# A change to a kernel

A Trainium2 kernel in raw Bass. Each change is traced through the code before it is run; then its result is given, and at the end why.

## The inputs

From the reference program:

~~~python
kernel_name = 'mk_decoder_postln_d1_seqx_r8_180b69'
~~~

The reference program's inputs, by name, type and shape:

~~~text
x: float32 [4, 256, 256]
ctx_2048: float32 [4, 256, 256]
L0_attn_W_K: float32 [16, 128, 256]
L0_attn_W_Q: float32 [16, 128, 256]
L0_attn_W_V: float32 [16, 128, 256]
L0_attn_W_O: float32 [256, 2048]
L0_xattn_q_w: float32 [256, 256]
L0_xattn_q_b: float32 [256]
L0_xattn_k_w: float32 [256, 256]
L0_xattn_k_b: float32 [256]
L0_xattn_v_w: float32 [256, 256]
L0_xattn_v_b: float32 [256]
L0_xattn_k_img_w: float32 [256, 256]
L0_xattn_k_img_b: float32 [256]
L0_xattn_v_img_w: float32 [256, 256]
L0_xattn_v_img_b: float32 [256]
L0_xattn_o_w: float32 [256, 256]
L0_xattn_o_b: float32 [256]
L0_xattn_norm_q_w: float32 [256]
L0_xattn_norm_k_w: float32 [256]
L0_xattn_norm_k_img_w: float32 [256]
L0_ffn_gate_w: float32 [256, 8]
L0_ffn_gate_b: float32 [8]
L0_ffn_w1: float32 [8, 256, 1024]
L0_ffn_b1: float32 [8, 1024]
L0_ffn_w2: float32 [8, 1024, 256]
L0_ffn_b2: float32 [8, 256]
~~~

## The kernel

This version passes the check below. Parts that the changes do not touch are left out, as marked.

~~~python
import concourse.bass as bass
from concourse import mybir
from contextlib import ExitStack
def build_decoder_layer(nc, xT_d, x_d, w_attn_d, ctxT_d, w_x_d, qb_d, kb_d, vb_d, ob_d, nq_d, nk_d,
                        gate_w_d, gate_b_d, w1_d, b1_d, w2_d, b2_d, xs_d, ys_d, out_d):
    f32 = mybir.dt.float32
    f32r = mybir.dt.float32r
    bf16 = mybir.dt.bfloat16
    u32 = mybir.dt.uint32
    i32 = mybir.dt.int32
    ALU = mybir.AluOpType
    ACT = mybir.ActivationFunctionType
    AX = mybir.AxisListType
    P = 128
    D = 256
    W = D + 2
    DC = D // P
    B = x_d.shape[1] // 2
    TT = x_d.shape[1]
    N = TT * P
    S = N // B
    PAIRS = w_attn_d.shape[0]
    H = 2 * PAIRS
    DH = P
    STEPS = H * B
    XH = 16
    XD = D // XH
    ITEMS = XH * B
    E = w1_d.shape[0]
    F = w1_d.shape[3]
    FC = F // P
    SCALE = float(DH) ** -0.5
    XSCALE = float(XD) ** -0.5
    MASKED = 1e10 * SCALE
    LN_EPS = 1e-5
    RMS_EPS = 1e-6
    PART = 512
    BIG = 3.0e38
    RSQRT_SEED = 1597463007.0
    AWAY = 4.0 * E * N
    CAP = N
    EARLY = 2
    ZROWS = N // 2
    ZFILLS = E * CAP // ZROWS
    ctx = ExitStack()
    with ctx:
        def sem(name):
            return ctx.enter_context(nc.semaphore(name))
        def sb(stack, name, shape, dt=f32):
            return stack.enter_context(nc.sbuf_tensor(name, shape, dt))
        acc_rows = sb(ctx, "acc", [P, TT, W])
        acc = acc_rows[:, :, 0:D]
        ident = sb(ctx, "ident", [P, P])
        stats = sb(ctx, "stats", [P, TT, 6])
        mv = sb(ctx, "mv", [P, TT, 2])
        rstd = sb(ctx, "rstd", [P, TT])
# ... lines 57 to 93 left out
        before = sb(ctx, "before", [P, P], bf16)
# ... lines 95 to 100 left out
        w_lh = sb(ctx, "w_lh", [P, TT, 2])
# ... lines 102 to 123 left out
        QT = [sb(s1, f"QT{i}", [P, N]) for i in range(2)]
        KT = [sb(s1, f"KT{i}", [P, N]) for i in range(2)]
        V = sb(s1, "V", [P, TT, 2 * DH])
        Sm = [sb(s1, f"Sm{i}", [P, 384]) for i in range(2)]
        Pr = [sb(s1, f"Pr{i}", [P, 384]) for i in range(2)]
        PT = [sb(s1, f"PT{i}", [P, 384]) for i in range(2)]
# ... lines 130 to 141 left out
        QS = [sb(s2, f"QS{i}", [P, XH // 2, S], f32r) for i in range(3)]
# ... lines 143 to 153 left out
        XK = [XK0, XK1, XK2]
# ... lines 155 to 173 left out
        ys = sb(s3, "ys", [P, D])
        y_hi = sb(s3, "y_hi", [P, TT, D])
        w2_hi, w2_lo = (w2_hi0, w2_hi1), (w2_lo0, w2_lo1)
        s3.close()
        bank = [ctx.enter_context(nc.psum_tensor(f"bank{i}", [P, 512], f32)) for i in range(8)]
# ... lines 179 to 182 left out
        ps_o = bank[6]
        ps_z = bank[7]
        ps_stack = bank[0:2]
        ps_xt = bank[6:8]
        ps_pv = bank[4]
        ps_m = bank[4]
        ps_zt = bank[5]
        ps_rank = bank[2]
        ps_gate = bank[3]
        ps_h = (bank[0], bank[1], bank[6], bank[7])
        names = """x_in00 x_in01 x_in1 acc_in wqk_in0 wqk_in1 wv_in wo_in misc_in
            x0_written slots_zeroed x_hi_act w_hi_act
            zeroed ident_ready mask_ready x_split wqk_hi_ready wqk_split wv_hi_ready wv_split wo_hi_ready wo_split
            qk_done qk_evac v_done v_evac s_done s_masked exp_done rinv_ready p_norm pt_done pt_evac
            pv_done zhi_ready zlo_ready o_done o_added chain
            x1_ready xt_done xt_evac
            xk_done xv_done k_ready k_ss v_ready q_done q_ready q_ss
            pool_step krs_ready stats_ready rstd_ready weights_ready ln_stats ln_rstd qrs_ready kst_ready qst_ready stk_done stk_evac_act stk_evac_dve const_ready padded v_ones
            xs_done xmax_ready xm_done xm_evac xm_in xst_done xexp_done xpv_done z_evac zt_done z_ready zb_done xz_evac
            xo_done xbias_ready xo_added ln_sums
            x2_ready x2t_done x2t_evac g_in g_done sub_ready gexp_done sel_ready rank_done slots_ready cum_ready
            xs_written xgs_in w_in0 w_in1 b2_in xg_in xgt_done xgt_ready h_done h_gelu h_hi_ready h_split w2_hi_ready w2_split y_done y_evac y_stored token_ready rows_ready
            ylo_in yhi_in0 yhi_in1 yhi_in2 yhi_in3 yhi_in4 yhi_in5 yhi_in6 yhi_in7 var_ready root_ready factors_ready out_ready out_written""".split()
        s = {n: sem(n) for n in names}
        block = ctx.enter_context(nc.Block())
        def pairs_loop(eng, body):
            body(0, first_pair=True)
            with eng.Fori(1, PAIRS - 1) as p:
                body(p)
            body(PAIRS - 1, last_pair=True)
        y_pairs = ys_d[2:2 * N + 2, :].rearrange("(t p k) d -> p t k d", p=P, k=2)
        ROUNDS = [(0, TT - 4), (TT - 4, TT - 2), (TT - 2, TT)]
        H_PARTS = (0, 3, 6)
        NP = len(H_PARTS)
        STACK_AT = ((), (7, 8, 9, 10, 11, 12, 13, 14), (0, 1, 3, 5, 7, 9, 11, 13), (0, 1, 3, 4, 6, 7, 9, 10))
        XO_AT = (44, 47, 49, 51, 64, 65, 81, 82)
        LAG = 9
        UNIT = 4
        ZUNIT = 8
        GROUP = 4
        STEPS_X = XO_AT[-2]
        LAST_ORDER = ((0, 0), (0, 1), (1, 0), (1, 1), (0, 2), (0, 3), (1, 2), (1, 3))
        def is_last(p):
            return isinstance(p, int) and p == PAIRS - 1
        def head_of(p, st):
            return LAST_ORDER[st] if is_last(p) else (st // B, st % B)
        def o_order(p, st, first_pair):
            if st < 3:
                return [] if first_pair else [(p - 1, 2 + 2 * st), (p - 1, 3 + 2 * st)]
            if is_last(p):
                return [(p, 0), (p, 1)] if st == 5 else [(p, 2), (p, 3)] if st == 6 else []
            return [(p, 0), (p, 1)] if st == 7 else []
        def z_needed(p, t):
            return 8 * p + (3, 4, 7, 8)[t // 2] if is_last(p) else 8 * p + 5 + t // 2
# ... lines 237 to 248 left out
        def head_rows(h):
            return slice(h % 2 * 4 * XD, (h % 2 + 1) * 4 * XD)
        @block.sync
        def _(sp):
# ... lines 253 to 259 left out
            sp.dma_start(w_raw[:, 3, :], w_attn_d[0, :, 3, :]).then_inc(s["wo_in"], 16)
            sp.dma_start(acc[:, :, :], x_d).then_inc(s["acc_in"], 16)
            sp.wait_ge(s["wqk_split"], 1)
            sp.dma_start(w_raw[:, 0, :], w_attn_d[1, :, 0, :]).then_inc(s["wqk_in0"], 16)
# ... lines 264 to 299 left out
            for u in range(ITEMS // UNIT):
# ... lines 301 to 306 left out
                if u == 11:
                    sp.wait_ge(s["xst_done"], 2 * XH)
                    sp.dma_start(b2[:, :, :], b2_d.rearrange("e d -> (e d)").partition_broadcast(P)
                                 .rearrange("p (e d) -> p e d", e=E)).then_inc(s["b2_in"], 16)
            sp.wait_ge(s["xst_done"], ITEMS)
            sp.wait_ge(s["xs_written"], 16 * 2 * ROUNDS[1][1])
            for e in range(EARLY):
                sp.dma_start(xg_s[:, e, :], xs_d[e * CAP:e * CAP + P, :]).then_inc(s["xgs_in"], 16)
            sp.wait_ge(s["cum_ready"], 1)
            sp.wait_ge(s["xs_written"], 16 * 2 * TT)
            lo = EARLY
            for e in range(E):
                skip = sp.value_load(first_i[0:1, e:e + 1], min_val=0, max_val=N // P - 1) if e < EARLY else 0
                hi = sp.value_load(cum_i[0:1, e:e + 1], min_val=EARLY + 1, max_val=EARLY + 3 * E)
                with sp.Fori(lo, hi) as i:
                    sp.wait_ge(s["xgt_ready"], i)
                    row = nc.s_assert_within((i - lo + skip) * P + e * CAP, e * CAP, (e + 1) * CAP - P,
                                             skip_runtime_bounds_check_because="an expert has at most CAP tokens")
                    sp.dma_start(xg[:, :], xs_d[bass.ds(row, P), :]).then_inc(s["xg_in"], 16)
                lo = hi
            sp.wait_ge(s["xgt_ready"], lo)
            sp.dma_start(xg[:, :], xs_d[0:P, :]).then_inc(s["xg_in"], 16)
            sp.wait_ge(s["y_stored"], lo * 16)
            sp.nop(nofuse=True)
            for t in range(TT):
                sp.dma_start(y_hi[:, t, :], y_pairs[:, t, 1, :]).then_inc(s[f"yhi_in{t}"], 16)
            for t in range(TT):
                sp.wait_ge(s["out_ready"], t + 1)
                sp.dma_start(out_d[:, t, :], acc[:, t, :]).then_inc(s["out_written"], 16)
            sp.wait_ge(s["out_written"], 16 * TT)
        @block.gpsimd
        def _(pool):
            g = nc.gpsimd
            pool.sem_inc(s["xgt_done"], 1)
            pool.sem_inc(s["h_gelu"], FC)
            pool.sem_inc(s["h_split"], NP)
            pool.sem_inc(s["y_done"], 1)
            pool.sem_inc(s["y_evac"], 1)
            pool.sem_inc(s["token_ready"], 2)
            g.memset(ident[:, :], 0.0).then_inc(s["zeroed"], 1)
            g.memset(mask[:, :], 0.0).then_inc(s["zeroed"], 1)
            g.memset(before[:, :], 0.0).then_inc(s["zeroed"], 1)
            pool.wait_ge(s["zeroed"], 3)
            g.affine_select(out=ident[:, :], in_=ident[:, :], compare_op=ALU.not_equal, fill=1.0,
                            base=0, pattern=[[-1, P]], channel_multiplier=1).then_inc(s["ident_ready"], 1)
            for at in (0, 256):
                g.affine_select(out=mask[:, at:at + P], in_=mask[:, at:at + P], compare_op=ALU.is_ge,
                                fill=MASKED, base=0, pattern=[[-1, P]],
                                channel_multiplier=1).then_inc(s["mask_ready"], 1)
# ... lines 356 to 378 left out
            def split(part, hi, lo, hi_sem, hi_count, done):
                pool.nop(nofuse=True)
                g.tensor_copy(hi[:, :], w_raw[:, part, :]).then_inc(hi_sem, 1)
                pool.wait_ge(hi_sem, hi_count)
                g.tensor_tensor(lo[:, :], w_raw[:, part, :], hi[:, :].bitcast(f32), ALU.subtract).then_inc(done, 1)
            def split_wo(p, first_pair=False):
                pool.wait_ge(s["wo_in"], 16 * p + 16)
                if not first_pair:
                    pool.wait_ge(s["o_done"], TT * p)
                split(3, wo_hi, wo_lo, s["wo_hi_ready"], p + 1, s["wo_split"])
# ... lines 389 to 403 left out
            pool_steps = [0]
            def stepped(ins):
                pool_steps[0] += 1
                ins.then_inc(s["pool_step"], 1)
                pool.wait_ge(s["pool_step"], pool_steps[0])
            def stack_make(u):
# ... lines 410 to 420 left out
                stepped(g.tensor_copy(hi, two))
                g.tensor_tensor(lo, one, first_hi, ALU.subtract).then_inc(done, 1)
                pool.wait_ge(done, t + 1)
            def rsqrt(dst, src, scale, eps, a, z):
                x, xh, y, t = nt_a[:, a:z], nt_c[:, a:z], dst[:, a:z], nt_b[:, a:z]
                stepped(g.tensor_scalar(x, src, scale, eps, ALU.mult, ALU.add))
                stepped(g.tensor_scalar(xh, x, -0.5, None, ALU.mult))
                stepped(g.tensor_scalar(y.bitcast(i32), x.bitcast(i32), -0.5, RSQRT_SEED, ALU.mult, ALU.add))
                for _ in range(3):
                    stepped(g.tensor_tensor(t, y, y, ALU.mult))
                    stepped(g.tensor_tensor(t, t, xh, ALU.mult))
                    stepped(g.tensor_scalar(t, t, 1.5, None, ALU.add))
                    stepped(g.tensor_tensor(y, y, t, ALU.mult))
            def q_scale(a, z):
                pool.wait_ge(s["q_ss"], z)
                rsqrt(qrs, qss[:, a:z], 1.0 / D / XSCALE ** 2, RMS_EPS / XSCALE ** 2, a, z)
            def scatter(r):
                t0, t1 = ROUNDS[r]
                if r == 0:
                    pool.wait_ge(s["slots_zeroed"], 16 * ZFILLS)
                pool.wait_ge(s["slots_ready"], r + 1)
                for t in range(t0, t1):
                    for k in range(2):
                        g.indirect_dma_start(xs_d, bass.IndirectOffsetOnAxis(ap=slot_i[:, t, k:k + 1], axis=0),
                                             acc_rows[:, t, :], None).then_inc(s["xs_written"], 16)
            pool.wait_ge(s["wo_split"], PAIRS)
            for i in range(2):
# ... lines 448 to 469 left out
            for t in range(TT):
                g.tensor_tensor(acc[:, t, :], acc[:, t, :], rows_bc[:, 2, :], ALU.add).then_inc(s["xbias_ready"], 1)
            for b in range(2):
                pool.wait_ge(s["stats_ready"], b + 1)
                rsqrt(rstd, mv[:, 2 * b:2 * b + 2, 1], 1.0, LN_EPS, 2 * b, 2 * b + 2)
                pool.sem_inc(s["rstd_ready"], 1)
            scatter(0)
            scatter(1)
            pool.wait_ge(s["xgs_in"], 16 * EARLY)
            scatter(2)
            def store_rows():
                g.indirect_dma_start(ys_d, bass.IndirectOffsetOnAxis(ap=row_i[:, 0:1], axis=0), ys[:, :], None)\
                    .then_inc(s["y_stored"], 16)
            for e in range(EARLY):
                pool.wait_ge(s["y_evac"], e + 2)
                store_rows()
            pool.wait_ge(s["cum_ready"], 1)
            lo = EARLY
            for e in range(E):
                hi = pool.value_load(cum_i[0:1, e:e + 1], min_val=EARLY + 1, max_val=EARLY + 3 * E)
                if e == E - 1:
                    pool.wait_ge(s["y_stored"], lo * 16)
                    pool.nop(nofuse=True)
                    g.dma_start(y_lo[:, :, :], y_pairs[:, :, 0, :]).then_inc(s["ylo_in"], 16)
                with pool.Fori(lo, hi) as i:
                    pool.wait_ge(s["y_evac"], i + 2)
                    pool.nop(nofuse=True)
                    store_rows()
                lo = hi
        def o_bank(p, t):
            return ps_v if is_last(p) and t in (5, 7) else ps_o
        def v_bank(p, t):
            return ps_o if isinstance(p, int) and p == 0 and t % 2 == 1 else ps_v
        def z_bank(p, st):
            return ps_v if is_last(p) and st == 7 else ps_z
        def gate_bank(r):
            return ps_stack[1] if r == 0 else ps_gate
        def xt_bank(t):
            return ps_s[t % 2][:, 0:D] if t < 4 else ps_v[:, t % 2 * D:t % 2 * D + D]
        def q_bank(b):
            return ps_t if b < 2 else ps_v
        def stack_reads(n):
            batch, m = n // 8, n % 8
            return (6 * batch + (m + 1 if m < 4 else 5 + (m - 4) // 2), 2 * batch + (0 if m < 5 else (m - 3) // 2))
        def on_act(n):
            return n % 8 < 4 or n % 2 == 0
        @block.tensor
        def _(pe):
            mm = nc.tensor.matmul
            def three(out, lh, ll, rh, rl, start, stop):
                mm(out, lh, rh, start=start, stop=False)
                mm(out, lh, rl, start=False, stop=False)
                return mm(out, ll, rh, start=False, stop=stop)
# ... lines 523 to 549 left out
            def scores(p, st, first_pair):
                hh, b = head_of(p, st)
                pe.wait_ge(s["qk_evac"], 8 * p + 4 * hh + 2 * (b // 2) + 2)
                if not (first_pair and st < 2):
                    pe.wait_ge(s["s_masked"], 8 * p + st - 1)
                ps, q_, k_ = ps_s[st % 2], QT[hh], KT[hh]
                at = b * S
                mm(ps[:, 0:P], q_[:, at:at + P], k_[:, at:at + P], start=True, stop=True)
                mm(ps[:, P:P + S], q_[:, at + P:at + S], k_[:, at:at + S], start=True, stop=True)\
                    .then_inc(s["s_done"], 1)
            def transposes(i, buf, fill=False):
                pe.wait_ge(s["p_norm"], i + 1)
                if not fill:
                    pe.wait_ge(s["pt_evac"], i)
                for k in range(3):
                    last = nc.tensor.transpose(ps_t[:, k * P:(k + 1) * P], Pr[buf][:, k * P:(k + 1) * P], ident[:, :])
                last.then_inc(s["pt_done"], 1)
# ... lines 567 to 594 left out
            def xk_unit(t):
                pe.wait_ge(s["misc_in"], 16 * 8)
                pe.wait_ge(s["v_evac"], TT * PAIRS)
                if t >= 1:
                    pe.wait_ge(s["k_ready"], t)
                for c in range(DC):
                    last = mm(ps_v[:, 0:D], ctxT[:, c, t * P:(t + 1) * P], w_x[:, 1, c, :],
                              start=c == 0, stop=c == DC - 1)
                last.then_inc(s["xk_done"], 1)
            def xv_unit(t):
                pe.wait_ge(s["qk_evac"], 4 * H)
                if t >= 2:
                    pe.wait_ge(s["v_ready"], t - 1)
                for c in range(DC):
                    last = mm(ps_qk[t % 2][:, 0:D], ctxT[:, c, t * P:(t + 1) * P], w_x[:, 2, c, :],
                              start=c == 0, stop=c == DC - 1)
                last.then_inc(s["xv_done"], 1)
# ... lines 612 to 663 left out
            def xt_unit(t):
                pe.wait_ge(s["x1_ready"], t + 1)
                if t % 4 >= 2:
                    pe.wait_ge(s["xt_evac"], t - 1 if t < 4 else 6)
                for c in range(DC):
                    last = nc.tensor.transpose(xt_bank(t)[:, c * P:(c + 1) * P], acc[:, t, c * P:(c + 1) * P],
                                               ident[:, :])
                last.then_inc(s["xt_done"], 1)
# ... lines 672 to 682 left out
            def q_unit(b):
                q_tile(b, 0)
                q_tile(b, 1)
# ... lines 686 to 698 left out
            def m_unit(u):
                pe.wait_ge(s["xmax_ready"], UNIT * u + UNIT)
                if u >= 1:
                    pe.wait_ge(s["xm_evac"], u)
                    if u >= 3:
                        pe.wait_ge(s["z_evac"], u - 2)
                else:
                    pe.wait_ge(s["q_ready"], 2)
                nc.tensor.transpose(ps_m[0:8, S:S + P], xnmax[u % 2][:, 0:8], ident[:, :]).then_inc(s["xm_done"], 1)
            def x_scores_t(j):
                b, h = j // XH, j % XH
                if j % UNIT == 0:
                    pe.wait_ge(s["xm_in"], 32 * (j // UNIT + 1))
                if j >= 2:
                    pe.wait_ge(s["xexp_done"], j - 1)
                for kc in range(2):
                    last = mm(ps_xt[j % 2][:, kc * S:(kc + 1) * S], XK[b % 3][head_rows(h), h // 2, kc * P:(kc + 1) * P],
                              QS[b % 3][head_rows(h), h // 2, :], start=True, stop=True)
                last.then_inc(s["xst_done"], 1)
            def x_pv(g):
# ... lines 719 to 722 left out
                else:
                    pe.wait_ge(s["z_evac"], g)
                pe.wait_ge(s["xm_evac"], min(ITEMS // UNIT, (GROUP * g + 9) // UNIT + 1))
                pe.wait_ge(s["xexp_done"], GROUP * (g + 1))
                for kc in range(2):
# ... lines 728 to 732 left out
            def z_transposes(g):
                pe.wait_ge(s["z_evac"], g + 1)
                if g == 0:
                    pe.wait_ge(s["q_ready"], B)
                elif g % 2 == 0:
                    pe.wait_ge(s["xz_evac"], g // 2)
                for qt in range(2):
                    at = qt * S + g % 2 * P
                    last = nc.tensor.transpose(ps_zt[:, at:at + P], zt[g % 2][:, qt * P:(qt + 1) * P], ident[:, :])
                last.then_inc(s["zt_done"], 1)
            def z_back(u):
                pe.wait_ge(s["z_ready"], u + 1)
                for qt in range(2):
                    last = nc.tensor.transpose(ps_zt[:, qt * P:(qt + 1) * P], z_tok[u % 2][:, qt * P:(qt + 1) * P],
                                               ident[:, :])
                last.then_inc(s["zb_done"], 1)
# ... lines 749 to 763 left out
            def x2t_unit(v):
                pe.wait_ge(s["x2_ready"], 2 * v + 2)
                if v >= 2:
                    pe.wait_ge(s["x2t_evac"], v - 1)
                for t in (2 * v, 2 * v + 1):
                    for c in range(DC):
                        at = (t % 2 * DC + c) * P
                        last = nc.tensor.transpose(ps_stack[v % 2][:, at:at + P], acc[:, t, c * P:(c + 1) * P], ident[:, :])
                last.then_inc(s["x2t_done"], 1)
# ... lines 773 to 796 left out
            def xg_transposes(i):
                if isinstance(i, int) and i < EARLY:
                    pe.wait_ge(s["xgs_in"], 16 * EARLY)
                    src = xg_s[:, i, :]
                else:
                    pe.wait_ge(s["xg_in"], (i - EARLY) * 16 + 16)
                    src = xg[:, :]
                for c in range(DC):
                    last = nc.tensor.transpose(bank[4][:, c * P:(c + 1) * P], src[:, c * P:(c + 1) * P], ident[:, :])
                last.then_inc(s["xgt_done"], 1)
            def h_products(e, i, a, z):
                if a == 0:
                    pe.wait_ge(s[f"w_in{e % 2}"], 32 * (e // 2 + 1))
                    pe.wait_ge(s["xgt_ready"], i + 1)
                for f in range(a, z):
                    pe.wait_ge(s["h_gelu"], i * FC + f + FC - 3)
                    for c in range(DC):
                        last = mm(ps_h[f % 4][:, 0:P], w1[e % 2][:, c, f * P:(f + 1) * P], xgT[:, c, :],
                                  start=c == 0, stop=c == DC - 1)
                    last.then_inc(s["h_done"], 1)
            def y_products(e, i):
                rows_late = isinstance(i, int) and i == EARLY - 1
                if not rows_late:
                    xg_transposes(i + 1)
                pe.wait_ge(s["y_evac"], i + 1)
                pe.wait_ge(s["w2_split"], e + 1)
                for q in range(NP):
                    part = range(H_PARTS[q], (H_PARTS + (FC,))[q + 1])
                    pe.wait_ge(s["h_hi_ready"], i * NP + q + 1)
                    for f in part:
                        mm(bank[5][:, 0:D], hT_hi[:, f, :], w2_hi[e % 2][:, f, :], start=f == 0, stop=False)
                        mm(bank[5][:, 0:D], hT_hi[:, f, :], w2_lo[e % 2][:, f, :], start=False, stop=False)
                    pe.wait_ge(s["h_split"], i * NP + NP + 1 + q)
                    for f in part:
                        last = mm(bank[5][:, 0:D], hT_lo[:, f, :], w2_hi[e % 2][:, f, :], start=False, stop=f == FC - 1)
                last.then_inc(s["y_done"], 1)
                if rows_late:
                    xg_transposes(i + 1)
            def ffn_tile(e, i):
                h_products(e, i, 0, FC)
                y_products(e, i)
            def keep_warm(n, out):
                for _ in range(n):
                    mm(out[:, :], ones_bf[:, :], ones_bf[:, :].unsqueeze(1).to_broadcast([P, 4, P]), start=True, stop=True)
# ... lines 841 to 916 left out
        def _(act):
            A = nc.scalar.activation
            def qk_evac(p, hh, u):
                act.wait_ge(s["qk_done"], 8 * p + 4 * hh + u + 1)
                dst = (QT if u % 2 == 0 else KT)[hh][:, u // 2 * 512:u // 2 * 512 + 512]
                A(dst, ps_qk[u % 2][:, :], ACT.Copy, scale=1.0 if u % 2 == 0 else -SCALE).then_inc(s["qk_evac"], 1)
            def v_evac(p, t):
                act.wait_ge(s["v_done"], TT * p + t + 1)
                A(V[:, t, :], v_bank(p, t)[:, 0:D], ACT.Copy).then_inc(s["v_evac"], 1)
            def z_high(p, st):
                hh, b = head_of(p, st)
                act.wait_ge(s["pv_done"], 8 * p + st + 1)
                A(z_hi[:, hh, b * S:(b + 1) * S], z_bank(p, st)[:, 0:S], ACT.Copy).then_inc(s["zhi_ready"], 1)
            def exps(p, st, first_pair):
                buf = st % 2
                act.wait_ge(s["s_masked"], 8 * p + st + 1)
                if not (first_pair and st < 2):
                    act.wait_ge(s["pt_done"], 8 * p + st - 1)
                A(Pr[buf][:, 0:P], Sm[buf][:, 0:P], ACT.Exp, bias=nmax[buf][:, 0:1], scale=-1.0,
                  accum_out=rsum[buf][:, 0:1])
                A(Pr[buf][:, P:384], Sm[buf][:, P:384], ACT.Exp, bias=nmax[buf][:, 1:2], scale=-1.0,
                  accum_out=rsum[buf][:, 1:2]).then_inc(s["exp_done"], 1)
            def k_squares(t):
                act.wait_ge(s["k_ready"], t + 1)
                if t >= 1:
                    act.wait_ge(s["k_ss"], t)
                A(junk[:, :], k_tok[:, t, :], ACT.Square, accum_out=kss[:, t:t + 1]).then_inc(s["k_ss"], 1)
            def xv_evac(t):
                act.wait_ge(s["xv_done"], t + 1)
                if t == 0:
                    act.wait_ge(s["v_ones"], B)
                A(Vd[t // 2][:, t % 2, :, 0:XD], ps_qk[t % 2][:, 0:D].rearrange("p (h d) -> p h d", h=XH), ACT.Copy)\
                    .then_inc(s["v_ready"], 1)
# ... lines 950 to 971 left out
            def high_x(half, c):
                act.wait_ge(s["x_in1" if half else "x_in01"], 16)
                cols = slice(half * 512, (half + 1) * 512)
                A(xT_hi[:, c, cols], xT_raw[:, c, cols], ACT.Copy).then_inc(s["x_hi_act"], 1)
            def high_w(part, hi, loaded):
                act.wait_ge(s[loaded], 16)
                A(hi[:, :], w_raw[:, part, :], ACT.Copy).then_inc(s["w_hi_act"], 1)
# ... lines 979 to 990 left out
            def stack_read(n):
                b, k, j, q = n // 8, n // 4 % 2, n // 2 % 2, n % 2
                cols = slice(j * P, (j + 1) * P)
                if not on_act(n):
                    return
                act.wait_ge(s["stk_done"], n + 1)
                A((XK, QS)[k][b % 3][:, 4 * q:4 * q + 4, cols], ps_stack[q][:, :].rearrange("p (a n) -> p a n", a=4),
                  ACT.Copy).then_inc(s["stk_evac_act"], 1)
            def q_squares(t):
                act.wait_ge(s["q_ready"], t // 2 + 1)
                if t >= 1:
                    act.wait_ge(s["q_ss"], t)
                else:
                    act.wait_ge(s["k_ss"], TT)
                if t == 2:
                    act.wait_ge(s["ln_sums"], TT // 2 + 1)
                A(junk[:, :], q_tok[:, t, :], ACT.Square, accum_out=qss[:, t:t + 1]).then_inc(s["q_ss"], 1)
            def q_root(a, z):
                act.wait_ge(s["q_ss"], z)
                A(qrs[:, a:z], qss[:, a:z], ACT.Sqrt, scale=1.0 / D / XSCALE ** 2, bias=eps_q[:, 0:1])\
                    .then_inc(s["root_ready"], 1)
            def xt_evac(t):
                act.wait_ge(s["xt_done"], t + 1)
                A(xT1[:, :, t * P:(t + 1) * P], xt_bank(t).rearrange("p (c n) -> p c n", c=DC),
                  ACT.Copy).then_inc(s["xt_evac"], 1)
            def xt_evac_two(t):
                act.wait_ge(s["xt_done"], t + 2)
                A(xT1[:, :, t * P:(t + 2) * P].rearrange("p c (t n) -> p t c n", t=2),
                  ps_v[:, :].rearrange("p (t c n) -> p t c n", t=2, c=DC), ACT.Copy).then_inc(s["xt_evac"], 2)
            def m_evac(u):
                act.wait_ge(s["xm_done"], u + 1)
                if u >= 2:
                    act.wait_ge(s["xm_in"], 32 * (u - 1))
                A(xnmT[u % 2][0:8, :], ps_m[0:8, S:S + P], ACT.Copy).then_inc(s["xm_evac"], 1)
            def x_exps(j):
                act.wait_ge(s["xst_done"], j + 1)
                if j >= 8:
                    act.wait_ge(s["xpv_done"], (j - 8) // GROUP + 1)
                A(xPT[j % 8][:, :, :], ps_xt[j % 2][:, :].rearrange("p (a n) -> p a n", a=2), ACT.Exp)\
                    .then_inc(s["xexp_done"], 1)
            def z_evac(g):
                act.wait_ge(s["xpv_done"], g + 1)
                if g >= 2:
                    act.wait_ge(s["zt_done"], g - 1)
                A(zt[g % 2][:, :], ps_pv[:, 0:S], ACT.Copy).then_inc(s["z_evac"], 1)
            def xz_evac(u):
                b = u // 2
                act.wait_ge(s["zb_done"], u + 1)
                if b >= 2:
                    act.wait_ge(s["xo_done"], 2 * (b - 1))
                A(xz[b % 2][:, u % 2, :], ps_zt[:, 0:S], ACT.Identity, bias=vb_col[:, u % 2:u % 2 + 1])\
                    .then_inc(s["xz_evac"], 1)
            def x2t_evac(v):
                act.wait_ge(s["x2t_done"], v + 1)
                A(xT1[:, :, 2 * v * P:(2 * v + 2) * P].rearrange("p c (t n) -> p t c n", t=2),
                  ps_stack[v % 2][:, :].rearrange("p (t c n) -> p t c n", t=2, c=DC), ACT.Copy).then_inc(s["x2t_evac"], 1)
            def w2_high(e, a=0, z=FC):
                act.wait_ge(s[f"w_in{e % 2}"], 32 * (e // 2 + 1))
                for f in range(a, z, 2):
                    last = A(w2_hi[e % 2][:, f:f + 2, :], w2[e % 2][:, f:f + 2, :], ACT.Copy)
                if z == FC:
                    last.then_inc(s["w2_hi_ready"], 1)
            def gate_exp():
                act.wait_ge(s["sub_ready"], 1)
                A(probs[:, :, :], probs[:, :, :], ACT.Exp).then_inc(s["gexp_done"], 1)
# ... lines 1056 to 1066 left out
            def late_squares(a, z):
                half = TT // 2
                act.wait_ge(s["q_ss"], half)
                for t in range(a, z):
                    act.wait_ge(s["ln_sums"], t + 1)
                    A(junk[:, :], acc[:, t, :], ACT.Square, bias=ln_neg[:, t - half:t - half + 1],
                      accum_out=ln_sq[:, t - half:t - half + 1]).then_inc(s["ln_sums"], 1)
            def late_root():
                act.wait_ge(s["ln_sums"], TT + 1)
                A(rstd[:, TT // 2:TT], ln_sq[:, :], ACT.Sqrt, scale=1.0 / D, bias=eps_ln[:, 0:1])\
                    .then_inc(s["root_ready"], 1)
            def norm_root(count, a, z):
                act.wait_ge(s["var_ready"], count)
                A(rstd[:, a:z], mv[:, a:z, 1], ACT.Sqrt, bias=eps_ln[:, 0:1]).then_inc(s["root_ready"], 1)
            z_high(PAIRS - 1, 7)
            xt_evac(0)
# ... lines 1083 to 1097 left out
            for i in range(STEPS_X):
# ... lines 1099 to 1130 left out
                if i in (51, 52, 54, 55):
                    at = 2 * (51, 52, 54, 55).index(i)
                    w2_high(0, at, at + 2)
                if i in (61, 62, 63, 64):
# ... lines 1135 to 1140 left out
            def gelus(e, i):
                for f in range(FC):
                    act.wait_ge(s["h_done"], i * FC + f + 1)
                    if f in H_PARTS:
                        act.wait_ge(s["h_split"], i * NP + 1 + H_PARTS.index(f))
                    A(hT[:, f, :], ps_h[f % 4][:, 0:P], ACT.Gelu_apprx_tanh, bias=b1[:, e, f:f + 1])\
                        .then_inc(s["h_gelu"], 1)
            for e in range(EARLY):
                gelus(e, e)
            act.wait_ge(s["cum_ready"], 1)
            lo = EARLY
            for e in range(E):
                hi = act.value_load(cum_i[0:1, e:e + 1], min_val=EARLY + 1, max_val=EARLY + 3 * E)
                if 1 <= e < E - 1:
                    act.wait_ge(s["y_done"], lo + 1)
                    d = s[f"w_in{(e + 1) % 2}"]
                    act.dma_start(w1[(e + 1) % 2][:, :, :], w1_d[e + 1]).then_inc(d, 16)
                    act.dma_start(w2[(e + 1) % 2][:, :, :], w2_d[e + 1]).then_inc(d, 16)
                with act.Fori(lo, hi) as i:
                    gelus(e, i)
                if EARLY <= e + 1 < E:
                    w2_high(e + 1)
                lo = hi
            for g in range(TT // 2):
                norm_root(3 + g, 2 * g, 2 * g + 2)
                act.wait_ge(s["factors_ready"], g + 1)
                for t in (2 * g, 2 * g + 1):
                    A(acc[:, t, :], acc[:, t, :], ACT.Identity, scale=rstd[:, t:t + 1], bias=shift[:, t:t + 1])\
                        .then_inc(s["out_ready"], 1)
        @block.vector
        def _(dve):
            v = nc.vector
            chain_count = [0]
            def chained(ins):
                chain_count[0] += 1
                ins.then_inc(s["chain"], 1)
                dve.wait_ge(s["chain"], chain_count[0])
            def inverse(dst, count):
                dve.wait_ge(s["root_ready"], count)
                return v.reciprocal(dst, dst)
            def low_x(half, c):
                cols = slice(half * 512, (half + 1) * 512)
                v.tensor_tensor(xT_lo[:, c, cols], xT_raw[:, c, cols], xT_hi[:, c, cols].bitcast(f32),
                                ALU.subtract).then_inc(s["x_split"], 1)
            def low_w(part, hi, lo, done):
                v.tensor_tensor(lo[:, :], w_raw[:, part, :], hi[:, :].bitcast(f32), ALU.subtract).then_inc(done, 1)
            def mask_max(p, st, first_pair):
                buf = st % 2
                dve.wait_ge(s["s_done"], 8 * p + st + 1)
                if not (first_pair and st < 2):
                    dve.wait_ge(s["exp_done"], 8 * p + st - 1)
                dve.nop(nofuse=True)
                for a, z in ((0, P), (P, 384)):
                    last = v.tensor_tensor_reduce(out=Sm[buf][:, a:z], in0=ps_s[buf][:, a:z], in1=mask[:, a:z],
                                                  scale=1.0, scalar=BIG, op0=ALU.add, op1=ALU.min,
                                                  accum_out=nmax[buf][:, (a > 0):(a > 0) + 1])
                last.then_inc(s["s_masked"], 1)
            def pt_evac(i, buf, fill=False):
                dve.wait_ge(s["pt_done"], i + 1)
                if not fill:
                    dve.wait_ge(s["pv_done"], i - 1)
                v.tensor_copy(PT[buf][:, :], ps_t[:, 0:384]).then_inc(s["pt_evac"], 1)
            def o_add(p, t, start=False):
                m = TT * p + t
                dve.wait_ge(s["o_done"], m + 1)
                if not start:
                    dve.wait_ge(s["o_added"], m)
                v.tensor_tensor(acc[:, t, :], acc[:, t, :], o_bank(p, t)[:, 0:D], ALU.add).then_inc(s["o_added"], 1)
            def z_low(p, st):
                hh, b = head_of(p, st)
                dve.wait_ge(s["zhi_ready"], 8 * p + st + 1)
                cols = slice(b * S, (b + 1) * S)
                v.tensor_tensor(z_lo[:, hh, cols], z_bank(p, st)[:, 0:S], z_hi[:, hh, cols].bitcast(f32), ALU.subtract)\
                    .then_inc(s["zlo_ready"], 1)
            def normalise(i, buf):
                dve.wait_ge(s["exp_done"], i + 1)
                v.reciprocal(rinv[buf][:, :], rsum[buf][:, :]).then_inc(s["rinv_ready"], 1)
                dve.wait_ge(s["rinv_ready"], i + 1)
                v.tensor_scalar(Pr[buf][:, 0:P], Pr[buf][:, 0:P], rinv[buf][:, 0:1], None, ALU.mult)
                v.tensor_scalar(Pr[buf][:, P:384], Pr[buf][:, P:384], rinv[buf][:, 1:2], None, ALU.mult)\
                    .then_inc(s["p_norm"], 1)
            def k_add(t):
                dve.wait_ge(s["xk_done"], t + 1)
                if t == 0:
                    dve.wait_ge(s["misc_in"], 16 * 8)
                v.tensor_tensor(k_tok[:, t, :], ps_v[:, 0:D], rows_bc[:, 1, :], ALU.add).then_inc(s["k_ready"], 1)
            def soften(p, first_pair=False, last_pair=False):
                for st in range(8):
# ... lines 1229 to 1249 left out
            def rows_stats(a, z, ready):
                dve.wait_ge(s["o_added"], TT * (PAIRS - 1) + z)
                for t in range(a, z):
                    last = v.bn_stats(stats[:, t, :], acc[:, t, :])
                chained(last)
                for t in range(a, z):
                    last = v.bn_aggr(mv[:, t, :], stats[:, t, :])
                last.then_inc(s[ready], 1)
# ... lines 1258 to 1275 left out
            def stack_make(u):
# ... lines 1277 to 1283 left out
                chained(v.tensor_copy(hi, two))
                v.tensor_tensor(lo, one, first_hi, ALU.subtract).then_inc(s["qst_ready"], 1)
            def stack_read(n):
                b, k, j, q = n // 8, n // 4 % 2, n // 2 % 2, n % 2
                cols = slice(j * P, (j + 1) * P)
                if on_act(n):
                    return
                dve.wait_ge(s["stk_done"], n + 1)
                v.tensor_copy(QS[b % 3][:, 4 * q:4 * q + 4, cols],
                              ps_stack[q][:, :].rearrange("p (a n) -> p a n", a=4)).then_inc(s["stk_evac_dve"], 1)
            def row_stats(t):
                chained(v.bn_stats(stats[:, t, :], acc[:, t, :]))
                return v.bn_aggr(mv[:, t, :], stats[:, t, :])
            def norm_apply(t, ready):
                v.tensor_scalar(acc[:, t, :], acc[:, t, :], mv[:, t, 0:1], rstd[:, t:t + 1],
                                ALU.subtract, ALU.mult).then_inc(ready, 1)
            def late_apply(t):
                v.tensor_scalar(acc[:, t, :], acc[:, t, :], ln_neg[:, t - TT // 2:t - TT // 2 + 1], rstd[:, t:t + 1],
                                ALU.add, ALU.mult).then_inc(s["x1_ready"], 1)
            def q_add(b):
                dve.wait_ge(s["q_done"], b + 1)
                v.tensor_tensor(q_tok[:, 2 * b:2 * b + 2, :], q_bank(b)[:, :].rearrange("p (t d) -> p t d", t=2),
                                rows_bc[:, 0, :].unsqueeze(1).to_broadcast([P, 2, D]), ALU.add).then_inc(s["q_ready"], 1)
            def x_max(i):
                h, u = i % UNIT, i // UNIT
                dve.wait_ge(s["xs_done"], i + 1)
                if h == 0 and u >= 2:
                    dve.wait_ge(s["xm_done"], u - 1)
                at = h % 2 * 4 + h // 2 * 2
                v.tensor_reduce(xnmax[u % 2][:, at:at + 2], ps_s[i % 2][:, :].rearrange("p (a n) -> p a n", a=2), AX.X,
                                ALU.max, negate=True).then_inc(s["xmax_ready"], 1)
            def z_normalise(u):
                dve.wait_ge(s["zt_done"], 2 * u + 2)
                if u >= 2:
                    dve.wait_ge(s["zb_done"], u - 1)
                z = ps_zt[:, :].rearrange("p (n d) -> p n d", d=2 * XD)
                chained(v.reciprocal(z_rinv[:, :], z[:, :, XD]))
                v.tensor_tensor(z_tok[u % 2][:, :].rearrange("p (n d) -> p n d", d=XD), z[:, :, 0:XD],
                                z_rinv[:, :].unsqueeze(2).to_broadcast([P, 16, XD]), ALU.mult).then_inc(s["z_ready"], 1)
            def xo_add(t, stats_sem="chain"):
                dve.wait_ge(s["xo_done"], t + 1)
                dve.wait_ge(s["xbias_ready"], TT)
                v.tensor_tensor(acc[:, t, :], acc[:, t, :], ps_stack[t % 2][:, 0:D], ALU.add).then_inc(s["xo_added"], 1)
                dve.wait_ge(s["xo_added"], t + 1)
                if stats_sem == "chain":
                    chained(row_stats(t))
                else:
                    row_stats(t).then_inc(s[stats_sem], 1)
            def over_experts(a, t0, t1):
                return a.unsqueeze(2).to_broadcast([P, t1 - t0, E])
            def gate_logits(r):
                t0, t1 = ROUNDS[r]
                n = t1 - t0
                dve.wait_ge(s["g_done"], r + 1)
                chained(v.tensor_tensor(logits[:, t0:t1, :], gate_bank(r)[:, t0 * E * E:t1 * E * E].rearrange("p (t a) -> p t a", t=n)[:, :, 0:E],
                                        gate_b[:, :].unsqueeze(1).to_broadcast([P, n, E]), ALU.add))
                for t in range(t0, t1):
                    last = v.max(top[:, t, :], logits[:, t, :])
                chained(last)
            def gate_index(r):
                t0, t1 = ROUNDS[r]
                for t in range(t0, t1):
                    last = v.max_index(top_i[:, t, :], top[:, t, :], logits[:, t, :])
                chained(last)
# ... lines 1348 to 1357 left out
            def over_all(a):
                return a.unsqueeze(2).to_broadcast([P, TT, E])
            def gate_shift():
                v.tensor_tensor(probs[:, :, :], logits[:, :, :], over_all(top[:, :, 0]), ALU.subtract)\
                    .then_inc(s["sub_ready"], 1)
            def gate_weights():
                dve.wait_ge(s["gexp_done"], 1)
                chained(v.tensor_reduce(w12[:, :], probs[:, :, :], AX.X, ALU.add))
                chained(v.reciprocal(w12[:, :], w12[:, :]))
                chained(v.tensor_tensor(probs[:, :, :], probs[:, :, :], over_all(w12[:, :]), ALU.mult))
                chained(v.tensor_tensor(comb[:, :, :], probs[:, :, :], sel[:, 0:TT, :], ALU.mult))
                chained(v.tensor_reduce(w12[:, :], comb[:, :, :], AX.X, ALU.add))
                chained(v.reciprocal(w12[:, :], w12[:, :]))
                chained(v.tensor_tensor(comb[:, :, :], comb[:, :, :], over_all(w12[:, :]), ALU.mult))
# ... lines 1372 to 1400 left out
            def rows_of(e, pair):
                v.scalar_tensor_tensor(out=row_f[:, :], in0=pair[:, 1:2], scalar=float(e), in1=pair[:, 0:1],
                                       op0=ALU.is_lt, op1=ALU.add).then_inc(s["rows_ready"], 1)
            def xgt_evac(count_done, take=True):
                dve.wait_ge(s["xgt_done"], count_done)
                if take:
                    v.tensor_copy(token[:, :], xg[:, D:W]).then_inc(s["token_ready"], 1)
                v.tensor_copy(xgT[:, :, :], bank[4][:, 0:D].rearrange("p (c n) -> p c n", c=DC))\
                    .then_inc(s["xgt_ready"], 1)
            def w2_low(e, a=0, z=FC):
                dve.wait_ge(s["w2_hi_ready"], e + 1)
                for f in range(a, z, 2):
                    last = v.tensor_tensor(w2_lo[e % 2][:, f:f + 2, :], w2[e % 2][:, f:f + 2, :],
                                           w2_hi[e % 2][:, f:f + 2, :].bitcast(f32), ALU.subtract)
                if z == FC:
                    last.then_inc(s["w2_split"], 1)
            def h_splits(i):
                for q in range(NP):
                    part = slice(H_PARTS[q], (H_PARTS + (FC,))[q + 1])
                    dve.wait_ge(s["h_gelu"], i * FC + FC + part.stop)
                    if q == 0:
                        dve.wait_ge(s["y_done"], i + 1)
                    v.tensor_copy(hT_hi[:, part, :], hT[:, part, :]).then_inc(s["h_hi_ready"], 1)
                    dve.wait_ge(s["h_hi_ready"], i * NP + q + 1)
                    v.tensor_tensor(hT_lo[:, part, :], hT[:, part, :], hT_hi[:, part, :].bitcast(f32),
                                    ALU.subtract).then_inc(s["h_split"], 1)
            def y_add(e, i):
                dve.wait_ge(s["y_done"], i + 2)
                dve.wait_ge(s["rows_ready"], i + 1)
                if not (isinstance(i, int) and i == 0):
                    dve.wait_ge(s["y_stored"], i * 16)
                v.tensor_copy(row_i[:, :], row_f[:, :])
                v.tensor_tensor(ys[:, :], bank[5][:, 0:D], b2[:, e, :], ALU.add).then_inc(s["y_evac"], 1)
            def root_two(t):
                x, xh, r = dn
# ... lines 1436 to 1443 left out
            def slot_weights():
                for k in range(2):
                    chained(v.tensor_tensor(slot_t[:, :, :], slot[:, :, :], over_all(slot_lh[:, :, k]), ALU.is_equal))
                    chained(v.tensor_tensor(slot_t[:, :, :], slot_t[:, :, :], comb[:, :, :], ALU.mult))
                    chained(v.tensor_reduce(w_lh[:, :, k], slot_t[:, :, :], AX.X, ALU.add))
# ... lines 1449 to 1532 left out
            slots(2)
            dve.wait_ge(s["b2_in"], 16)
            for e in range(EARLY):
                if e == 0:
# ... lines 1537 to 1544 left out
                    slot_weights()
                    rows_of(e, xg_s[:, e, D:W])
                    xgt_evac(e + 3)
                    y_add(e, e)
            lo = EARLY
            for e in range(E):
                hi = dve.value_load(cum_i[0:1, e:e + 1], min_val=EARLY + 1, max_val=EARLY + 3 * E)
                if e >= EARLY:
                    w2_low(e)
                with dve.Fori(lo, hi) as i:
                    h_splits(i)
                    dve.wait_ge(s["token_ready"], i + 1)
                    rows_of(e, token[:, :])
                    dve.wait_ge(s["rows_ready"], i + 1)
                    xgt_evac(i + 3)
                    y_add(e, i)
                lo = hi
            for t in range(TT):
                dve.wait_ge(s["ylo_in"], 16)
                last = v.scalar_tensor_tensor(out=acc[:, t, :], in0=y_lo[:, t, :], scalar=w_lh[:, t, 0:1],
                                              in1=acc[:, t, :], op0=ALU.mult, op1=ALU.add)
            chained(last)
            def factors(g):
                two = slice(2 * g, 2 * g + 2)
                chained(inverse(rstd[:, two], 7 + g))
                v.scalar_tensor_tensor(out=shift[:, two], in0=mv[:, two, 0], scalar=-1.0, in1=rstd[:, two],
                                       op0=ALU.mult, op1=ALU.mult).then_inc(s["factors_ready"], 1)
            for g in range(TT // 2):
                pair = (2 * g, 2 * g + 1)
                for t in pair:
                    dve.wait_ge(s[f"yhi_in{t}"], 16)
                    last = v.scalar_tensor_tensor(out=acc[:, t, :], in0=y_hi[:, t, :], scalar=w_lh[:, t, 1:2],
                                                  in1=acc[:, t, :], op0=ALU.mult, op1=ALU.add)
                chained(last)
                if g >= 1:
                    factors(g - 1)
                for t in pair:
                    last = v.bn_stats(stats[:, t, :], acc[:, t, :])
                chained(last)
                for t in pair:
                    last = v.bn_aggr(mv[:, t, :], stats[:, t, :])
                last.then_inc(s["var_ready"], 1)
            factors(TT // 2 - 1)
def kernel(**inputs):
    import numpy as np
    import concourse.bacc as bacc
    from concourse.bass_utils import run_bass_kernel_spmd
    g = {k: np.asarray(a) for k, a in inputs.items()}
    P = 128
    def chunks(a):
        n = a.shape[-2] // P
        b = a.reshape(*a.shape[:-2], n, P, a.shape[-1])
        return np.moveaxis(b, -3, -2)
    x = g["x"].reshape(-1, g["x"].shape[-1])
    c = g["ctx_2048"].reshape(-1, x.shape[1])
    pairs = g["L0_attn_W_Q"].shape[0] // 2
    def per_head(w):
        t = chunks(np.swapaxes(w, 1, 2))
        t = t.reshape(pairs, 2, *t.shape[1:])
        return np.moveaxis(t, 1, 2).reshape(pairs, P, 2, -1)
    wv = chunks(np.swapaxes(g["L0_attn_W_V"], 1, 2))
    wv = wv.reshape(pairs, 2, *wv.shape[1:])
    wv = np.transpose(wv, (0, 2, 3, 1, 4)).reshape(pairs, P, -1)
    wo = np.swapaxes(g["L0_attn_W_O"], 0, 1).reshape(pairs, 2, P, -1)
    wo = np.swapaxes(wo, 1, 2).reshape(pairs, P, -1)
    wqk = np.concatenate([per_head(g["L0_attn_W_Q"]), per_head(g["L0_attn_W_K"])], axis=-1)
    w_attn = np.concatenate([wqk, wv[:, :, None, :], wo[:, :, None, :]], axis=2)
    w_x = np.stack([chunks(np.swapaxes(g["L0_xattn_" + n], 0, 1)) for n in ("q_w", "k_img_w", "v_img_w", "o_w")],
                   axis=1)
    laid = {
        "xT": chunks(np.swapaxes(x, 0, 1)), "x": chunks(x), "w_attn": w_attn,
        "ctxT": chunks(np.swapaxes(c, 0, 1)), "w_x": w_x,
        "q_b": g["L0_xattn_q_b"], "k_b": g["L0_xattn_k_img_b"], "v_b": np.swapaxes(g["L0_xattn_v_img_b"].reshape(-1, P), 0, 1),
        "o_b": g["L0_xattn_o_b"], "nq": g["L0_xattn_norm_q_w"], "nk": g["L0_xattn_norm_k_img_w"],
        "gate_w": chunks(g["L0_ffn_gate_w"]), "gate_b": g["L0_ffn_gate_b"],
        "w1": chunks(g["L0_ffn_w1"]), "b1": np.moveaxis(g["L0_ffn_b1"].reshape(g["L0_ffn_b1"].shape[0], -1, P), 2, 0),
        "w2": chunks(g["L0_ffn_w2"]), "b2": g["L0_ffn_b2"],
    }
    nc = bacc.Bacc("TRN2", target_bir_lowering=False, num_devices=1)
    arrays, args = {}, []
    for name, a in laid.items():
        a = np.ascontiguousarray(a)
        arrays["in_" + name] = a
        args.append(nc.dram_tensor("in_" + name, a.shape, mybir.dt.from_np(a.dtype), kind="ExternalInput").ap())
    tiles = x.shape[0] // P
    slots = g["L0_ffn_w1"].shape[0] * x.shape[0]
    args.append(nc.dram_tensor("x_slots", (slots, x.shape[1] + 2), mybir.dt.float32, kind="Internal").ap())
    args.append(nc.dram_tensor("y_rows", (2 * x.shape[0] + 2, x.shape[1]), mybir.dt.float32, kind="Internal").ap())
    out = nc.dram_tensor("out", (P, tiles, x.shape[1]), mybir.dt.float32, kind="ExternalOutput").ap()
    build_decoder_layer(nc, *args, out)
    r = run_bass_kernel_spmd(nc, [arrays], core_ids=[0])
    y = np.asarray(r.results[0]["out"])
    return np.ascontiguousarray(np.swapaxes(y, 0, 1)).reshape(g["x"].shape)
~~~

## The check

Each version is built for the chip and then run in the instruction-level simulator with its race detector on. The run must end, and the outputs must be finite and agree with the reference within bounds. A version can fail by a data race, a semaphore race, a deadlock, NaN or inf, wrong values, a read of memory that it has not written, or a refusal by the build. The simulator fills memory that was never written with NaN and refuses most reads of bytes that still belong to an earlier tile. The race detector takes semaphore waits and drains, with what follows from them, as order. Queue order serves between TensorE's matmuls and transposes, except in the row-tile case below; on another engine it does not order a compute instruction's write after an earlier compute instruction's read, whatever the distance. It also counts as data races, when nothing orders them, two engines on one PSUM bank and 32-partition quadrant, reads included; two matmuls from different row tiles of one tiling mode into one bank and quadrant; and two Pool instructions in which different Q7 cores both read or both write the same 16 partitions, the cores being counted from each operand's start partition. A wait on an engine's compute instruction covers its earlier compute instructions. Most reads of SBUF or PSUM bytes last written under another tensor's name are refused, padding included.

## Change 1, to the kernel above

~~~diff
--- before.py
+++ after.py
@@ -201,7 +201,7 @@
             xs_done xmax_ready xm_done xm_evac xm_in xst_done xexp_done xpv_done z_evac zt_done z_ready zb_done xz_evac
             xo_done xbias_ready xo_added ln_sums
             x2_ready x2t_done x2t_evac g_in g_done sub_ready gexp_done sel_ready rank_done slots_ready cum_ready
-            xs_written xgs_in w_in0 w_in1 b2_in xg_in xgt_done xgt_ready h_done h_gelu h_hi_ready h_split w2_hi_ready w2_split y_done y_evac y_stored token_ready rows_ready
+            xs_written xgs_in w_in0 w_in1 b2_in xg_in xgt_done xgt_ready h_done h_gelu h_hi_ready h_split w2_hi_ready w2_split y_done lo_added hi_added last_applied y_evac y_stored token_ready rows_ready
             ylo_in yhi_in0 yhi_in1 yhi_in2 yhi_in3 yhi_in4 yhi_in5 yhi_in6 yhi_in7 var_ready root_ready factors_ready out_ready out_written""".split()
         s = {n: sem(n) for n in names}
         block = ctx.enter_context(nc.Block())
@@ -210,6 +210,7 @@
             with eng.Fori(1, PAIRS - 1) as p:
                 body(p)
             body(PAIRS - 1, last_pair=True)
+        ON_POOL = (3, 5)
         y_pairs = ys_d[2:2 * N + 2, :].rearrange("(t p k) d -> p t k d", p=P, k=2)
         ROUNDS = [(0, TT - 4), (TT - 4, TT - 2), (TT - 2, TT)]
         H_PARTS = (0, 3, 6)
@@ -331,7 +332,10 @@
             for t in range(TT):
                 sp.dma_start(y_hi[:, t, :], y_pairs[:, t, 1, :]).then_inc(s[f"yhi_in{t}"], 16)
             for t in range(TT):
-                sp.wait_ge(s["out_ready"], t + 1)
+                if t == TT - 2:
+                    sp.wait_ge(s["last_applied"], 1)
+                else:
+                    sp.wait_ge(s["out_ready"], min(t + 1, TT - 1))
                 sp.dma_start(out_d[:, t, :], acc[:, t, :]).then_inc(s["out_written"], 16)
             sp.wait_ge(s["out_written"], 16 * TT)
         @block.gpsimd
@@ -496,6 +500,11 @@
                     pool.nop(nofuse=True)
                     store_rows()
                 lo = hi
+            for n, t in enumerate(ON_POOL):
+                pool.wait_ge(s[f"yhi_in{t}"], 16)
+                pool.wait_ge(s["lo_added"], 1)
+                g.scalar_tensor_tensor(out=acc[:, t, :], in0=y_hi[:, t, :], scalar=w_lh[:, t, 1:2], in1=acc[:, t, :],
+                                       op0=ALU.mult, op1=ALU.add).then_inc(s["hi_added"], 1)
         def o_bank(p, t):
             return ps_v if is_last(p) and t in (5, 7) else ps_o
         def v_bank(p, t):
@@ -1165,6 +1174,8 @@
                 norm_root(3 + g, 2 * g, 2 * g + 2)
                 act.wait_ge(s["factors_ready"], g + 1)
                 for t in (2 * g, 2 * g + 1):
+                    if t == TT - 2:
+                        continue
                     A(acc[:, t, :], acc[:, t, :], ACT.Identity, scale=rstd[:, t:t + 1], bias=shift[:, t:t + 1])\
                         .then_inc(s["out_ready"], 1)
         @block.vector
@@ -1563,7 +1574,8 @@
                 dve.wait_ge(s["ylo_in"], 16)
                 last = v.scalar_tensor_tensor(out=acc[:, t, :], in0=y_lo[:, t, :], scalar=w_lh[:, t, 0:1],
                                               in1=acc[:, t, :], op0=ALU.mult, op1=ALU.add)
-            chained(last)
+            last.then_inc(s["lo_added"], 1)
+            dve.wait_ge(s["lo_added"], 1)
             def factors(g):
                 two = slice(2 * g, 2 * g + 2)
                 chained(inverse(rstd[:, two], 7 + g))
@@ -1572,6 +1584,8 @@
             for g in range(TT // 2):
                 pair = (2 * g, 2 * g + 1)
                 for t in pair:
+                    if t in ON_POOL:
+                        continue
                     dve.wait_ge(s[f"yhi_in{t}"], 16)
                     last = v.scalar_tensor_tensor(out=acc[:, t, :], in0=y_hi[:, t, :], scalar=w_lh[:, t, 1:2],
                                                   in1=acc[:, t, :], op0=ALU.mult, op1=ALU.add)
@@ -1579,12 +1593,16 @@
                 if g >= 1:
                     factors(g - 1)
                 for t in pair:
+                    if t in ON_POOL:
+                        dve.wait_ge(s["hi_added"], ON_POOL.index(t) + 1)
                     last = v.bn_stats(stats[:, t, :], acc[:, t, :])
                 chained(last)
                 for t in pair:
                     last = v.bn_aggr(mv[:, t, :], stats[:, t, :])
                 last.then_inc(s["var_ready"], 1)
             factors(TT // 2 - 1)
+            v.tensor_scalar(acc[:, TT - 2, :], acc[:, TT - 2, :], mv[:, TT - 2, 0:1], rstd[:, TT - 2:TT - 1],
+                            ALU.subtract, ALU.mult).then_inc(s["last_applied"], 1)
 def kernel(**inputs):
     import numpy as np
     import concourse.bacc as bacc
~~~

### Trace

1. The diff in order:
   - Names: three semaphores, `lo_added`, `hi_added`, `last_applied`.
   - `ON_POOL = (3, 5)`.
   - SP output loop: the wait for t = TT-2 becomes `last_applied`, and the others use `min(t + 1, TT - 1)`.
   - Pool tail: two `scalar_tensor_tensor` on `acc[:, t, :]`, reading `y_hi` and `w_lh`.
   - ACT: the apply at t = TT-2 is skipped, with its `out_ready` increment.
   - DVE: the chained wait after the low adds becomes `lo_added`; the high adds at t = 3, 5 are skipped; `hi_added` waits come before `bn_stats`; a final `tensor_scalar` on `acc[:, TT-2, :]` is added.
   - No new buffer, so no space sum.

2. Semaphore count. The rows of the old list hold 9, 4, 10, 11, 6, 3, 8, 16, 13, 4, 11, 19 and 14 names, 128 in all. With three more it is 131, against the 256 per core that the Trainium skill's overview gives. TT is 8: the names run to `yhi_in7`, and `LAST_ORDER` covers eight steps with B = 4. So TT-2 is 6.

3. `out_ready` counts. ACT walks g = 0..3 and applies t = 0, 1, 2, 3, 4, 5, then `continue` at 6, then 7. The increments give 1, 2, 3, 4, 5, 6 and 7. SP waits t = 0 for 1, t = 3 for 4, t = 5 for 6, t = 6 for `last_applied` 1, and t = 7 for min(8, 7) = 7. The value 7 comes only with the apply of tile 7. The eight stores still sum to `16 * TT`.

4. Do the Pool adds see finished low adds? DVE runs eight low adds for t = 0..7, and `last.then_inc(s["lo_added"], 1)` sits on t = 7. A wait on an engine's compute instruction covers its earlier compute instructions, so Pool's `pool.wait_ge(s["lo_added"], 1)` covers the writes of `acc[:, 3]` and `acc[:, 5]`. `lo_added` has one increment in the program, and both waits ask for 1.

5. Who writes `y_hi` and `w_lh`? `y_hi[:, t, :]` comes from the SP DMA with a semaphore per tile, and Pool waits for the full 16 on `yhi_in3` or `yhi_in5`. DVE no longer waits on those two, and needs neither: its own reads are t = 0, 1, 2, 4, 6, 7, each after its own wait. `w_lh[:, :, 1]` is written by `slot_weights()` on DVE, inside `chained`, before the expert loop. It is earlier than the `lo_added` instruction on the same queue, so the same wait covers it. Both reads use the writers' own names.

6. Older accesses to `acc[:, 3]` and `acc[:, 5]`. The scatters read `acc_rows` by DMA. SP waits `xs_written` for `16 * 2 * TT` before the gathers whose rows lead through PE and DVE to the stores, and the low adds already overwrite the same bytes after that. Pool follows the low adds, so it inherits that order.

7. Could Pool's add collide with DVE while both run? DVE skips t = 3 and 5 in the high adds.
   - g = 0: pair (0, 1), neither on Pool.
   - g = 1: DVE adds t = 2, `last` is that add, and it is chained. Then `bn_stats` of 2, a wait for `hi_added` 1, and `bn_stats` of 3.
   - g = 2: it adds 4, chains, runs `bn_stats` of 4, waits for 2, and runs `bn_stats` of 5.
   - g = 3: it adds 6 and 7.

   The writes are disjoint slices of the row, and every read of a Pool tile has its wait. `last` is defined in each pair, since no pair is wholly in `ON_POOL`.

8. Can `hi_added` ≥ 1 be met by the wrong add? The two increments come from consecutive Pool instructions, tile 3 then tile 5. The engine's queue is strict FIFO, and each Q7 core takes its own share in order. The instruction completes when all eight cores are done, so tile 5's completion implies tile 3's. The value 1 is therefore reached only with tile 3. The two adds touch different columns on the same partitions from start partition 0, so every partition stays with one core and no cross-core overlap arises.

9. Legality of the Pool operation. All operands are SBUF fp32: `acc`, `y_hi`, a [P, 1] `w_lh` column, and `acc` again as `in1`. None is PSUM, which is the access forbidden to GpSimd. Output equals `in1` element for element, so there is no shifted overlap. The Trainium skill does not say whether this opcode exists on GpSimd; the printed Pool code uses `tensor_scalar` and `tensor_tensor`, elementwise relatives. This remains a risk for the builder, without a line that shows a refusal. The port shared with DVE costs time only.

10. Later access by ACT to tiles 3 and 5. ACT's apply reads and writes `acc[:, 3]` after `var_ready` and `factors_ready`. Those follow DVE's `bn_stats`, which follows the `hi_added` wait. The chain holds for tile 5 as well.

11. The new last `tensor_scalar` on DVE. It reads `rstd[:, 6:7]`, written by the reciprocal in `chained(inverse(rstd[:, two], 7 + g))` with g = 3, so the wait on `chain` orders it. It reads `mv[:, 6, 0:1]`, written by `bn_aggr` without a chain. Is that a same-engine read too early? `last.then_inc(s["var_ready"], 1)` feeds `norm_root(6, 6, 8)`, whose wait is `var_ready` ≥ 6. Its `root_ready` increment is what `inverse` waits for at 10. The order passes through ACT and closes it.

12. The write of `acc[:, 6]`. The earlier DVE write, its high add, is before the chained add of tile 7. The earlier read, `bn_stats` of 6, is before the chained `bn_stats` of 7. ACT no longer touches tile 6 here. SP stores it after `last_applied`. ACT's apply of tile 7 only reads `rstd` and `shift` while DVE reads `rstd`; nobody writes either.

13. Values. ACT computed x · rstd − mean · rstd. DVE computes (x − mean) · rstd, the same number up to rounding. Both scalars are fp32 [P, 1]. The Pool add repeats the DVE formula with the same column `1:2`.

14. Chain count. One `chained` call is gone, and `chain_count` is a Python tally over the emitted increments, so later waits shrink with it. No printed wait outside DVE uses `chain`.

15. Waiting cycles. Pool reaches its tail after its last `store_rows`. SP's high loads need `y_stored` at `lo * 16`, all issued by then. DVE's low adds need `ylo_in`, issued by Pool before its last loop. DVE then needs `hi_added`, which needs only those two. SP waits for `last_applied`, at the end of DVE, which needs ACT's `root_ready` 10. ACT's waits up to there are on `var_ready` and `factors_ready` of g ≤ 2, and never on SP's stores. No ring forms.

16. Lines left out, such as `slots`, `root_two` and `late_sums`, do not decide these tail accesses. The forecast is a pass. The riskiest new access is Pool's read and write of `acc[:, 3, :]` between DVE's low add and `bn_stats`, closed by `pool.wait_ge(s["lo_added"], 1)` and `dve.wait_ge(s["hi_added"], ON_POOL.index(t) + 1)`. The remaining doubt is a build refusal of the Pool opcode.

Verdict before the run: it passes the check (chance of passing: 79 in 100).

### Result

The version was refused by the build.

~~~text
ValueError: I-1154: Engine Pool is invalid for TensorScalarPtr instruction. Must be DVE. A scalar_tensor_tensor runs only on the Vector engine (DVE), and the compiler refuses the program. Use nc.vector.scalar_tensor_tensor
  line 1652, in kernel: build_decoder_layer(nc, *args, out)
  line 341, in build_decoder_layer: @block.gpsimd
  line 506, in _: g.scalar_tensor_tensor(out=acc[:, t, :], in0=y_hi[:, t, :], scalar=w_lh[:, t, 1:2], in1=acc[:, t, :],
~~~

## Trying a fix

Step 9 left open whether Pool takes this operation. The refusal answers it: the build rejects I-1154, a TensorScalarPtr instruction on Pool, at line 506, the `g.scalar_tensor_tensor` of change 1. A repair that keeps both adds on Pool: a broadcast `tensor_tensor` product, a wait, then a `tensor_tensor` add, avoiding every pointer scalar.

~~~diff
--- before.py
+++ after.py
@@ -504,6 +504,6 @@
                 pool.wait_ge(s[f"yhi_in{t}"], 16)
                 pool.wait_ge(s["lo_added"], 1)
-                g.scalar_tensor_tensor(out=acc[:, t, :], in0=y_hi[:, t, :], scalar=w_lh[:, t, 1:2], in1=acc[:, t, :],
-                                       op0=ALU.mult, op1=ALU.add).then_inc(s["hi_added"], 1)
+                stepped(g.tensor_tensor(y_hi[:, t, :], y_hi[:, t, :], w_lh[:, t, 1:2].to_broadcast([P, D]), ALU.mult))
+                g.tensor_tensor(acc[:, t, :], acc[:, t, :], y_hi[:, t, :], ALU.add).then_inc(s["hi_added"], 1)
         def o_bank(p, t):
             return ps_v if is_last(p) and t in (5, 7) else ps_o
~~~

Pool already runs `tensor_tensor`, and neither new instruction has a pointer scalar. `stepped` orders the product before the add that reads it; nobody else uses `y_hi` tiles 3 and 5 after their loads. The `hi_added` counts stay 1 and 2. The risks are the `to_broadcast` view on Pool, the `pool_step` tally if a left-out line uses it otherwise, and a race hidden by the refusal. A pass is likely. Chance of passing: 87 in 100.

The patched version passed the check.

The run confirms that the build accepts both Pool `tensor_tensor` instructions, the broadcast view included, and that the check passes, though not on a chip. The patch cures the fault; it gives up the single fused Pool instruction per tile. The try's "avoiding every pointer scalar" asks more than the message does: the message refuses the TensorScalarPtr instruction on Pool and explains that "A scalar_tensor_tensor runs only on the Vector engine (DVE)".

## Why change 1 failed

The build settles it: a `scalar_tensor_tensor` runs only on the Vector engine. That rule comes from the message, and operand memory and dtype play no part in it. Before the change, the same operation with the same operands stood under `v.scalar_tensor_tensor` in the DVE loop for every t, and that engine protected it.

On a chip. The build refuses this version, so no program exists and nothing reaches a chip.

The trace in hindsight. Step 9 went wrong. It leaned on `tensor_scalar` and `tensor_tensor` as "elementwise relatives", and the verdict stayed a pass at 79. Neither relative has the form used here: a per-partition scalar together with a second tensor and two ALU operations. All printed `scalar_tensor_tensor` calls of the passing kernel (`rows_of`, the low and high adds, `factors`) are issued through `v`, and none through `g`. That should have made the builder's engine check the leading suspicion, though the printed code alone does not state the rule.

Step 16 did name the right doubt, but only as a remainder after a forecast of a pass. Step 15 has a slip that changes nothing: ACT also waits for `var_ready` 6, that of g = 3, before its `root_ready` 10. DVE raises it before it waits for that `root_ready`, so there is still no ring. On recount, steps 3, 4, 8 and 11 hold: `out_ready` reaches 7, one `lo_added` covers the low adds, `hi_added` rises with tile 3 first, and the wait for `root_ready` 10 matches `7 + g`. They could not matter to the failing version, which is never built, but the patched version rests on the same order and passed.

To carry over. When a change moves a Vector instruction to Pool, check that this very operation is allowed on Pool before tracing its semaphores. A `scalar_tensor_tensor` is refused there, while the patched version's `tensor_tensor` product with a broadcast [P, 1] column, followed by a `tensor_tensor` add, is accepted.
